# A change to a kernel

A Trainium2 kernel in Tile. Each change is traced through the code before it is run; then its result is given, and at the end why.

## The inputs

From the reference program:

~~~python
kernel_name = 'mk_decoder_postln_d1_seqx_r8_1fca56'
~~~

The reference program's inputs, by name, type and shape:

~~~text
x: float32 [32, 64, 512]
ctx_4096: float32 [32, 64, 512]
L0_attn_freqs_cos: float32 [1, 64]
L0_attn_freqs_sin: float32 [1, 64]
L0_attn_wq: float32 [4096, 512]
L0_attn_wk: float32 [1024, 512]
L0_attn_wv: float32 [1024, 512]
L0_attn_wo: float32 [512, 4096]
L0_attn_k_cache: float32 [128, 32, 8, 128]
L0_attn_v_cache: float32 [128, 32, 8, 128]
L0_attn_block_idx: int32 [16]
L0_xattn_Wq: float32 [512, 4096]
L0_xattn_bq: float32 [4096]
L0_xattn_Wkv: float32 [512, 2048]
L0_xattn_bkv: float32 [2048]
L0_xattn_Wo: float32 [4096, 512]
L0_xattn_bo: float32 [512]
L0_ffn_W: float32 [512, 512]
L0_ffn_b: float32 [512]
L0_ffn_A: float32 [8, 512, 16]
L0_ffn_B: float32 [8, 16, 512]
L0_ffn_p_scores: float32 [8]
~~~

## The kernel

This version passes the check below. Parts that the changes do not touch are left out, as marked.

~~~python
import math
from contextlib import ExitStack
import concourse.bass as bass
import concourse.tile as tile
from concourse import mybir
from concourse.masks import make_identity
from concourse._compat import with_exitstack
F32 = mybir.dt.float32
I32 = mybir.dt.int32
AF = mybir.ActivationFunctionType
ALU = mybir.AluOpType
AX = mybir.AxisListType
PSUM = bass.MemoryType.PSUM
P = 128
DIM = 512
NH, NKV, HD = 32, 8, 128
REP = NH // NKV
NT = 2048
SEQ = 64
TB = 512
NTB = NT // TB
TPB = TB // P
NC = DIM // P
# ... lines 24 to 28 left out
SQ = 32
NQD = P // SQ
NBK = NKEY // SQ
# ... lines 32 to 36 left out
NE, RANK = 8, 16
# ... lines 38 to 72 left out
):
# ... lines 74 to 76 left out
    small = ctx.enter_context(tc.tile_pool(name="small", bufs=4))
    big = ctx.enter_context(tc.tile_pool(name="big", bufs=1))
    dram = ctx.enter_context(tc.tile_pool(name="dram", bufs=1, space=bass.MemoryType.DRAM))
# ... lines 80 to 85 left out
    acc = [act.tile([P, TPB, DIM], F32, tag=f"acc{b}", name=f"acc{b}") for b in range(NTB)]
    xT = []
    rooms = act.tile([P, 2, NC, TB], F32, name="xT")
    wqs = act.tile([P, 7, 2, 256], F32, name="wq")
# ... lines 90 to 92 left out
    def load_features(dst, src, tb, queue=nc.sync):
# ... lines 94 to 103 left out
    psum = []
    special = {}
    def bank(shape, name, tag=None):
        if tag in special:
            v = special[tag]
            return v.rearrange("p (a b) -> p a b", a=shape[1])
        return psum[-1].tile(shape, F32, tag=tag or "ps", name=name)
    def transpose_rows(src, dst, j, name, tag=None, eng=None):
# ... lines 112 to 114 left out
        eng = eng or (nc.vector.tensor_copy if j % 2 else nc.scalar.copy)
        eng(dst[:, :, j * P : (j + 1) * P], pt)
    def transpose_block(tb, name, tags):
        for j in range(TPB):
            transpose_rows(acc[tb][:, j, :], xT[tb], j, f"{name}_{tb}_{j}", tags[j])
    def turn_rows(src, room, j):
        nc.vector.transpose(room[:, :, :, j], src.rearrange("p (b f) -> p b f", f=SQ))
    def move_rows(room, dst):
        blocks = room.rearrange("f (c r) t j -> f r c (t j)", r=NQD)
        for a in range(NQD):
            for r in range(NQD):
                nc.sync.dma_start(
                    out=dst[r * SQ : (r + 1) * SQ, :, a * P : (a + 1) * P],
                    in_=blocks[a * SQ : (a + 1) * SQ, r, :, :],
                )
    def layernorm(tb, name):
        for part in layernorm_parts(tb, name):
            part()
    def layernorm_parts(tb, name, by_act=False):
# ... lines 134 to 136 left out
        def stats():
            for j in range(TPB):
                st = small.tile([P, 6], F32, tag="st", name=f"st_{name}_{tb}_{j}")
                nc.vector.bn_stats(st, a[:, j, :])
                nc.vector.bn_aggr(mv[:, j, :], st)
            nc.vector.tensor_scalar_add(rstd, mv[:, :, 1], LN_EPS)
            nc.scalar.activation(rstd, rstd, AF.Sqrt)
        def scale():
# ... lines 145 to 150 left out
        def scale_by_act():
            nc.vector.reciprocal(rstd, rstd)
            shift = small.tile([P, TPB], F32, tag="shift", name=f"shift_{name}_{tb}")
            nc.vector.scalar_tensor_tensor(shift, mv[:, :, 0], -1.0, rstd, ALU.mult, ALU.mult)
            for j in range(TPB):
                nc.scalar.activation(
                    a[:, j, :], a[:, j, :], AF.Identity, bias=shift[:, j : j + 1],
                    scale=rstd[:, j : j + 1],
                )
        return stats, scale_by_act if by_act else scale
    def layernorm_tile(tb, j, name):
        a = acc[tb][:, j, :]
        st = small.tile([P, 6], F32, tag="st", name=f"st_{name}_{tb}_{j}")
# ... lines 164 to 200 left out
    def load_right(src, name, eng, queue=nc.sync, first=None, held=None):
# ... lines 202 to 225 left out
    def token_sums(src, name, eng, pool=big, tag="tx"):
        b = {(i, j): src[:, quarter(i, j)[0], quarter(i, j)[1]]
             for i in range(2) for j in range(2)}
        t = {i: txs[:, i - 1, :, :] if tag == "tx" else
             pool.tile([P, 2, HF], F32, tag=f"{tag}{i}", name=f"{name}_{i}")
             for i in range(1, 5)}
        right_sums(eng, b[0, 0], b[0, 1], b[1, 0], b[1, 1], t)
        return {1: b[0, 0], 2: b[1, 0], 3: b[1, 1], 4: t[4], 5: t[1], 6: t[2], 7: t[3]}
    def output_tiles(name):
        return [big.tile([P, 2, TB], F32, tag=f"oT{j}", name=f"{name}_{j}") for j in range(2)]
    def output_sums(o, name, fourth_last=True):
        a = {(i, j): o[j][:, :, i * HF : (i + 1) * HF] for i in range(2) for j in range(2)}
        t = {i: big.tile([P, 2, HF], F32, tag=f"so{i}", name=f"{name}_{i}") for i in range(1, 5)}
        sub = ALU.subtract
# ... lines 240 to 247 left out
    class Product:
# ... lines 249 to 252 left out
        def read(self):
            while self.reads:
                self.reads.pop(0)()
        def mul(self, b, i, first=False):
# ... lines 257 to 266 left out
    class Queries(Product):
        def __init__(self, left, right, qT, name, tags, bias=None):
# ... lines 269 to 271 left out
            self.bias = bias
            self.early = False
        def final(self, y, i, j):
            c = self.c[i, j]
            if self.bias is None:
                nc.vector.tensor_tensor(c, y, c, ALU.add)
                return
            for m in range(2):
                nc.vector.scalar_tensor_tensor(
                    c[:, m, :], y[:, m, :], self.bias[2 * i + m], c[:, m, :], ALU.add, ALU.add
                )
        def step(self, i):
            c = self.c
            assert not self.reads
            if i == 1:
                nc.scalar.copy(c[1, 0], self.mul("x", 1, True))
            elif i == 2:
                x = self.mul("x", 2)
                if self.bias is None:
                    nc.scalar.copy(c[0, 0], x)
                else:
                    for m in range(2):
                        nc.scalar.activation(
                            c[0, 0][:, m, :], x[:, m, :], AF.Identity, bias=self.bias[m]
                        )
            elif i == 6:
                y = self.mul("y", 6, True)
                self.reads.append(lambda: nc.vector.tensor_tensor(c[0, 1], y, c[1, 0], ALU.add))
            elif i == 7:
                y = self.mul("y", 7)
                k = c[1, 1] if self.early else c[1, 0]
                self.reads.append(lambda: nc.vector.tensor_tensor(c[1, 1], y, k, ALU.add))
            elif i == 4:
                y = self.mul("y", 4)
                self.reads.append(lambda: self.final(y, 1, 0))
            elif i == 5 and self.early:
                z = self.mul("z", 5, True)
                self.reads.append(lambda: nc.vector.tensor_tensor(c[1, 1], z, c[1, 0], ALU.add))
            elif i == 5:
                z = self.mul("z", 5, True)
                self.corner = lambda: self.final(z, 1, 1)
            elif i == 3:
                z = self.mul("z", 3)
                self.reads.append(lambda: self.final(z, 0, 1))
    SETS = ((1, 5, 7, 6), (2, 4, 3))
    LEFT = {1: 0, 5: 1, 2: 2, 4: 3, 7: 4, 6: 5, 3: 6}
    RIGHT = {1: 0, 5: 1, 2: 2, 3: 3, 7: 4, 6: 5, 4: 6}
    DEEP_ORDER = (1, 5, 6, 2, 7, 3, 4)
    def inner_block(r, kc, nc_):
        v = r.rearrange("p (k kc) (m mc n) -> p k kc m mc n", kc=2, m=2, mc=2)
# ... lines 322 to 333 stand in the diff
            if left:
                tt(todo, p[4], p[0], p[1], sub)
                tt(todo, p[1], p[1], p[3], add)
                tt(todo, p[5], p[1], p[0], sub)
            else:
                tt(todo, p[4], p[3], p[1], sub)
                tt(todo, p[1], p[1], p[0], sub)
                tt(todo, p[5], p[3], p[1], sub)
# ... lines 342 to 358 stand in the diff
        outer(second, b)
        return first, second
    class DeepQueries:
        def __init__(self, left, right, d, qT, bias, name, tags):
            self.left, self.right, self.d, self.bias = left, right, d, bias
            self.name, self.tags = name, tags
            self.qT, self.q = qT, qT.rearrange("p (o i) (u v n) -> p o i u v n", i=2, u=2, v=2)
            self.banks, self.reads = {}, []
        def read(self):
            while self.reads:
                self.reads.pop(0)()
        def step(self, s, i):
            assert not self.reads
            js = SETS[s]
# ... lines 373 to 380 stand in the diff
                    start=(first and j == 0), stop=(j == len(js) - 1), skip_group_check=True,
                )
            o = o[:, : len(js), :]
            c = [self.d[:, 4 * s : 4 * s + len(js), k, :] for k in range(4)]
            def add(dst, y, k):
                self.reads.append(lambda: nc.vector.tensor_tensor(dst, y, k, ALU.add))
            if i == 1:
                nc.scalar.copy(c[2], o)
            elif i == 6:
# ... lines 390 to 396 stand in the diff
                add(c[0], o, c[2])
            elif i == 3:
                add(c[1], o, c[1])
        def post(self, s):
            d, g, add = self.d, nc.gpsimd, ALU.add
            if s == 0:
                d1, d5, d7, d6 = (d[:, k, :, :] for k in range(4))
                g.tensor_tensor(d6, d1, d6, add)
# ... lines 405 to 427 stand in the diff
            self.acc = acc[tb]
            self.c = {(i, j): acc[tb][:, quarter(i, j)[0], quarter(i, j)[1]]
                      for i in range(2) for j in range(2)}
        def add(self, y, i, j):
            c = self.c[i, j]
            self.reads.append(lambda: nc.vector.tensor_tensor(c, y, c, ALU.add))
        def step(self, i):
            assert not self.reads
            if i == 1:
                x = self.mul("x", 1, True)
                self.add(x, 0, 1)
                rest = self.acc[:, 2:, :].rearrange("p m (k n) -> p m k n", k=2)
                self.reads.append(lambda: nc.vector.tensor_tensor(
                    rest, x[:, :, None, :].to_broadcast([P, 2, 2, HF]), rest, ALU.add
                ))
            elif i == 2:
                self.add(self.mul("x", 2), 0, 0)
            elif i == 6:
                self.add(self.mul("y", 6, True), 0, 1)
            elif i == 7:
                self.add(self.mul("y", 7), 1, 1)
            elif i == 4:
                self.add(self.mul("y", 4), 1, 0)
            elif i == 5:
                self.add(self.mul("z", 5, True), 1, 1)
            elif i == 3:
                self.add(self.mul("z", 3), 0, 1)
    class KeysValues(Product):
        def __init__(self, left, right, c, bias, name, tags):
            super().__init__(left, right, name, tags)
            self.c, self.bias = c, bias
        def mul(self, b, i, first=False):
            if first:
                self.banks[b] = bank([P, 2, HF], f"{self.name}{b}", self.tags[b])
            o, w, t = self.banks[b], self.left[i], self.right[i]
            for k in range(2):
                nc.tensor.matmul(
                    o[:, 0, :], w[:, k, :HD], t[:, k, :], start=(first and k == 0),
# ... lines 466 to 474 left out
        def copy(self, dst, src, i):
            nc.scalar.activation(dst[:, 0, :], src[:, 0, :], AF.Identity, bias=self.bias[i])
            nc.scalar.copy(dst[:, 1, :], src[:, 1, :])
        def add(self, dst, a, b):
            self.reads.append(lambda: nc.vector.tensor_tensor(dst, a, b, ALU.add))
        def step(self, i):
            c = self.c
            assert not self.reads
            if i == 1:
                x = self.mul("x", 1, True)
                self.copy(c[0, 1], x, 0)
                self.copy(c[1, 0], x, 1)
            elif i == 2:
                self.copy(c[0, 0], self.mul("x", 2), 0)
            elif i == 6:
                y = self.mul("y", 6, True)
                self.add(c[0, 1], y, c[0, 1])
            elif i == 5:
                self.z = self.mul("z", 5, True)
            elif i == 7:
                y = self.mul("y", 7)
                self.add(c[1, 1], y, c[1, 0])
                self.add(c[1, 1], self.z, c[1, 1])
            elif i == 4:
                y = self.mul("y", 4)
                self.add(c[1, 0], y, c[1, 0])
            elif i == 3:
                z = self.mul("z", 3)
                self.add(c[0, 1], z, c[0, 1])
# ... lines 504 to 506 left out
    def kv_left_parts(gp, pre):
        w = operands(pre, f"xwkv{gp}")
        s21 = w[5]
        loads = []
        for dst, (k, m) in ((w[1], (0, 0)), (w[2], (1, 0)), (w[4], (1, 1)), (s21, (0, 1))):
            for i in range(2):
                c0 = (i * NKV + 2 * gp + m) * HD
                loads.append(lambda dst=dst, k=k, i=i, c0=c0: nc.sync.dma_start(
                    out=dst[:, :, i * HD : (i + 1) * HD],
                    in_=xwkv[k * HF : (k + 1) * HF, c0 : c0 + HD].rearrange(
                        "(c p) n -> p c n", p=P
                    ),
                ))
        return w, loads, lambda: left_sums(
            nc.gpsimd, w[1], w[2], s21, w[4], {1: w[5], 2: w[6], 3: w[7], 4: w[3]}
        )
    def load_kv_left(gp, pre):
        w, loads, sums = kv_left_parts(gp, pre)
        for load in loads:
            load()
        sums()
        return w
    def keys_values(gp, tb, tiles, tags):
        c = {(i, j): tiles[i][:, j, :, :] for i in range(2) for j in range(2)}
        bias = [bk[:, 2 * gp + i : 2 * gp + i + 1] for i in range(2)]
# ... lines 532 to 535 left out
    kvw, encT, encR = {}, {}, {}
    later = []
    with ExitStack() as ph:
        kv = ph.enter_context(tc.tile_pool(name="kv", bufs=2))
        kc = ph.enter_context(tc.tile_pool(name="kc", bufs=1))
        psum.append(ph.enter_context(tc.tile_pool(name="sps", bufs=1, space=PSUM)))
        sc = ph.enter_context(tc.tile_pool(name="sc", bufs=2, space=PSUM))
        sb = ph.enter_context(tc.tile_pool(name="sa", bufs=2))
        begin = ExitStack()
        begin.enter_context(tc.manual_schedule(engines={
            mybir.EngineType.PE, mybir.EngineType.DVE, mybir.EngineType.Pool,
            mybir.EngineType.Activation, mybir.EngineType.SP,
        }))
# ... lines 549 to 657 left out
        units = [(g, tb, h) for g in range(NKV) for tb in range(NTB) for h in range(REP)]
        qTs, Ts, pTs, oTs, pos, ps_ = {}, {}, {}, {}, {}, {}
        def scores(n, i):
# ... lines 661 to 672 left out
            nc.scalar.activation(
                p.rearrange("q (a k) -> q a k", a=2), s[:, :, :HALF], AF.Exp,
                bias=nmax, accum_out=den,
# ... lines 676 to 689 left out
        def turn(n, i):
# ... lines 691 to 693 left out
        def move(n, ranges=range(NQD), queue=nc.sync):
            if n // 2 not in pTs:
                pTs[n // 2] = sb.tile([P, NQD, NPC, P], F32, tag="pT", name=f"pT{n // 2}")
            for r in ranges:
                b0, nb, c0 = MOVES[n % 2][r]
                for a in range(NQD):
                    queue.dma_start(
                        out=pTs[n // 2][r * SQ : (r + 1) * SQ, a, c0 : c0 + nb, :],
                        in_=Ts[n][a * SQ : (a + 1) * SQ, b0 : b0 + nb, :, :].rearrange(
                            "p b t k -> p b (t k)"
                        ),
                    )
# ... lines 706 to 717 left out
        def shared_values(n):
# ... lines 719 to 731 left out
            if h == REP - 1:
                left = output_sums(oTs.pop(b), f"so{g}_{tb}")
                pjs[b] = Projection(left, wo_cur[g], tb, f"w{g}_{tb}", {k: "w" for k in "xyz"})
        wq_cur, wo_cur, tok, qrs, pjs, reads = {}, {}, {}, {}, {}, []
        wo_next = {}
        ORDER = (1, 2, 6, 7, 4, 5, 3)
        N = len(units)
        NB = N // REP
# ... lines 740 to 742 left out
        def start_queries(b, tags):
            g, tb, _ = units[b * REP]
            qTs[b] = big.tile([P, REP, TB], F32, tag="qT", name=f"qT{g}_{tb}", bufs=2)
            qrs[b] = Queries(wq_cur[g], tok.pop(b), qTs[b], f"q{g}_{tb}", tags)
        def q_step(n):
            b = n // REP + 1
            if b < NB:
                if b not in qrs:
                    start_queries(b, {"x": "q", "y": "w" if b == 1 else "q", "z": "q"})
                    qrs[b].todo = list((1, 2, 6, 5, 7, 3, 4) if b == 1 else ORDER)
                    qrs[b].early = b == 1
                i = qrs[b].todo.pop(0)
                qrs[b].step(i)
                reads.append(qrs[b].read)
                if i in (5, 7) and not qrs[b].early and not {5, 7} & set(qrs[b].todo):
                    reads.append(qrs[b].corner)
        def w_step(b):
            if not 0 <= b < NB:
                return
            pj = pjs[b]
# ... lines 763 to 791 left out
        sub = ALU.subtract
# ... lines 793 to 815 left out
        first = qrs[0]
# ... lines 817 to 841 left out
        ph.enter_context(tc.manual_schedule(engines={
            mybir.EngineType.PE, mybir.EngineType.DVE, mybir.EngineType.Activation
        }))
        short = {0, 1, 2, *range(N - REP, N - 1)}
        gathers = {4: 0, 5: 1, 6: 2, 8: 3}
        for n in range(N):
# ... lines 848 to 866 left out
            if n >= N - REP:
                if n == N - REP:
                    encT[0] = big.tile([P, NC, TB], F32, tag="qT", name="encT0", bufs=2)
# ... lines 870 to 875 left out
            steps = {0: "qwqw", 1: "qw q", 2: "wqwq", 3: "w qw"}[h]
            def step(place):
                if n < REP:
                    i = {(0, 0): 7, (0, 2): 4}.get((n, place))
                    if i:
                        last_products(i)
                        if i == 4:
                            token_sums(xTs[1], "tx1", nc.gpsimd)
                    elif (n, place) in ((0, 1), (0, 3), (1, 0), (1, 1), (1, 2), (2, 0), (2, 2)):
                        q_step(n)
                elif steps[place] == "q":
                    q_step(n)
                elif steps[place] == "w":
                    w_step(b - 2 if h < 2 else b - 1)
                flush()
# ... lines 891 to 922 left out
        encT[1] = big.tile([P, NC, TB], F32, tag="qT", name="encT1", bufs=2)
        load_pieces(encT[1], encT_in, 1, *range(NC))
        room = sb.tile([P, NBK, TPB, SQ], F32, tag="T", name="kvroom")
        room = room.rearrange("p b t k -> p (b t k)")
# ... lines 927 to 939 left out
        values(N - 2, 0, NKT)
# ... lines 941 to 946 left out
        values(N - 1, 0, NKT)
        shared_values(N - 1)
        pj = pjs[NB - 1]
        pj.tags = {"x": "w", "y": "po0", "z": "q"}
        pj.step(1)
        pj.read()
        kv_step(4)
        pj.step(2)
        pj.read()
        kv_step(3)
        store_kv(0, 0, tiles)
        encR[1] = token_sums(encT[1], "te1", nc.gpsimd, tag="so")
        for i in (6, 5, 7, 3, 4):
            pj.step(i)
            pj.read()
        psum.pop()
    with ExitStack() as ph:
        cb = ph.enter_context(tc.tile_pool(name="cb", bufs=1))
        bq = cb.tile([P, NH], F32, name="bq")
        bo = cb.tile([P, DIM], F32, name="bo")
        nc.scalar.dma_start(out=bq, in_=xbq)
        nc.scalar.dma_start(out=bo, in_=xbo.partition_broadcast(P))
        bz = cb.tile([P, DIM], F32, name="bz")
        pe = cb.tile([P, 1], F32, name="pe")
        wo_cur = {}
        flat = "p a b c -> p (a b c)"
        wl = (
            wqs.rearrange(flat).rearrange("p (j i n) -> p j i n", j=4, i=7),
            cb.tile([P, 3, 7, P], F32, name="wlb"),
        )
        tl = (
            rooms.rearrange(flat)[:, : 28 * P].rearrange("p (j i n) -> p j i n", j=4, i=7),
            cb.tile([P, 3, 7, P], F32, name="tlb"),
        )
        raw = txs.rearrange(flat).rearrange("p (c n) -> p c n", c=NC)
        d_in = cb.tile([P, 7, 4, P], F32, name="d_in")
        kv_room = cb.tile([P, 2, 2, 2, HF], F32, name="kv_room")
        raw0 = kv_room.rearrange("p a b c n -> p (a b c n)").rearrange("p (c n) -> p c n", c=NC)
        tl_all = [[dram.tile([P, n, 7, P], F32, name=f"tl{tb}_{n}") for n in (4, 3)]
                  for tb in range(NTB)]
# ... lines 987 to 996 stand in the diff
                )
            return parts
        def run(todo, count=None):
            for _ in range(len(todo) if count is None else min(count, len(todo))):
                todo.pop(0)()
        def deep_queries(n, tags):
# ... lines 1003 to 1011 stand in the diff
            nc.sync.dma_start(out=kvs[n], in_=kv_all[g][tb])
        held = []
        def load_xo(g):
            wo_cur[g] = load_right(
                xwo[g * REP * HD : (g + 1) * REP * HD, :], f"xwo{g}", nc.gpsimd, held=held
            )
# ... lines 1018 to 1049 stand in the diff
                for s in range(2):
                    for group in ((1, 5), (6, 2), (7,), (3, 4)):
                        for i in group:
# ... lines 1053 to 1064 stand in the diff
                pr = keys_values(gp, tb, tiles, {z: f"{z}{k % 2}" for z in "xyz"})
                q = queries(tb - 2, 1 - k % 2) if gp == 3 and tb >= 2 else None
                if q:
                    next(q)
                for i in KV_ORDER:
                    pr.step(i)
# ... lines 1071 to 1098 stand in the diff
        XYZ = {k: f"w{k}" for k in "xyz"}
        QS = [{"x": "qx", "z": "qz", "w": "qy"}, {"x": "qy", "z": "qz", "w": "qx"}]
        def scores(n):
            for pr in range(2):
                g, tb = units[n]
                s = sc.tile([P, 2 * REP, SEQ], F32, tag="sc", name=f"sx{g}_{tb}_{pr}")
                for i in range(2):
                    for h in range(REP):
                        for b in range(2):
                            c0 = i * P + b * SEQ
                            nc.tensor.matmul(
                                s[b * SEQ : (b + 1) * SEQ, i * REP + h, :],
                                qTs[n][:, h, pr * HF + c0 : pr * HF + c0 + SEQ],
# ... lines 1112 to 1117 left out
        def exponentials(n, pr):
            g, tb = units[n]
            s = ss.pop((n, pr))
            shape = [P, 2 * REP, SEQ]
            es[pr] = e = sb.tile(shape, F32, tag="e", name=f"ex{g}_{tb}_{pr}")
            nc.vector.tensor_tensor(e, s, mxs[pr][:, :, None].to_broadcast(shape), ALU.subtract)
            nc.scalar.activation(e, e, AF.Exp, scale=SCALE)
        def denominators(n, pr):
            dens[pr] = den = small.tile([P, 2 * REP], F32, tag="xden", name=f"denx{n}_{pr}")
            nc.vector.tensor_reduce(den, es[pr], AX.X, ALU.add)
        def weights(n, pr):
# ... lines 1129 to 1133 left out
        def turn(n, pr):
            g, tb = units[n]
            if pr == 0:
                Ts[n] = sb.tile([P, 2, TPB * REP, SQ], F32, tag="T", name=f"Tx{g}_{tb}", bufs=1)
# ... lines 1138 to 1141 left out
        def move(n):
            g, tb = units[n]
            T = Ts.pop(n)
            pT = sb.tile([P, 2, TPB * REP * SQ], F32, tag="pT", name=f"pTx{g}_{tb}", bufs=1)
            for b in range(2):
                for k in range(2):
                    for a in range(2):
                        o, i = b * SEQ + k * SQ, b * SEQ + a * SQ
                        nc.sync.dma_start(
                            out=pT[o : o + SQ, a, :],
                            in_=T[i : i + SQ, k, :, :].rearrange("p r j -> p (r j)"),
                        )
            pTs[n] = pT
        def attend(n):
            g, tb = units[n]
            oTs[n] = output_tiles(f"oTx{g}_{tb}")
            o5 = [o.rearrange("d h (q t b k) -> d t b h k q", t=TPB, b=2, q=TPB) for o in oTs[n]]
            po = {}
            for pr in range(2):
                for b in range(2):
                    name = f"pox{g}_{tb}_{pr}_{b}"
                    po[pr, b] = bank([P, 2, REP * SEQ], name, ("qy", "wz", "wx", "wy")[2 * pr + b])
# ... lines 1164 to 1175 left out
            bias = bv[:, g : g + 1]
            for pr in range(2):
                for j in range(2):
                    for b in range(2):
                        for i in range(2):
                            dst = o5[j][:, 2 * pr + i, b, :, :, :]
                            src = po[pr, b][:, i, j * HF // 2 : (j + 1) * HF // 2].rearrange(
                                "d (h k q) -> d h k q", h=2, q=TPB
                            )
                            if b == 0:
                                nc.scalar.activation(dst, src, AF.Identity, bias=bias)
                            else:
                                nc.vector.tensor_scalar(dst, src, bias, None, ALU.add)
            if 0 < n < N - 1:
                load_kv(n + 1)
            left = output_sums(oTs.pop(n), f"sox{g}_{tb}", False)
# ... lines 1192 to 1217 stand in the diff
                turns.append(lambda j=j: turn_rows(acc[tb][:, j, :], room, j))
            turns.append(lambda: move_rows(room, xT[tb]))
        def a_turn():
            if turns:
                turns.pop(0)()
# ... lines 1223 to 1233 stand in the diff
                nc.scalar.dma_start(
                    out=pe[e * RANK : (e + 1) * RANK, :],
                    in_=fp[e : e + 1].partition_broadcast(RANK),
                )
            ffn_w.extend((wf, af, bm))
        def feed_forward(tb, between=None):
            wf, af, bm = ffn_w
            pu = sc.tile([P, TB], F32, tag="sc", name=f"pu{tb}")
            for c in range(NC):
                nc.tensor.matmul(
                    pu, af[:, c, :], xT[tb][:, c, :], start=(c == 0), stop=(c == NC - 1)
                )
            uT = sb.tile([P, TB], F32, tag="uT", name=f"uT{tb}")
            nc.vector.tensor_scalar(uT, pu, pe, None, ALU.mult)
            for i in range(TPB):
                if between and i == TPB - 1:
                    between()
                u = f"{tb}_{i}"
                cols = slice(i, None, TPB) if tb < 2 else slice(i * P, (i + 1) * P)
                a = acc[tb][:, i, :]
                pz = bank([P, DIM], f"pz{u}", (("qx", "qz") * 2 if tb < 2 else FREE)[i])
                pm = bank([P, DIM], f"pm{u}", ("qy", "wz" if tb > 1 else "wx")[i % 2])
                for c in range(NC):
                    nc.tensor.matmul(
                        pz, xT[tb][:, c, cols], wf[:, c, :], start=(c == 0), stop=(c == NC - 1)
                    )
                    if c == (NC - 1 if i == 0 else 1):
                        nc.tensor.matmul(pm, uT[:, cols], bm, start=True, stop=True)
                nrm = small.tile([P, 2], F32, tag="nrm", name=f"nrm{u}")
                sqm = sb.tile([P, DIM], F32, tag="en", name=f"sqm{u}", bufs=3)
                nc.scalar.activation(sqm, pm, AF.Square, accum_out=nrm[:, 1:2])
                z = sb.tile([P, DIM], F32, tag="en", name=f"z{u}", bufs=3)
                nc.vector.tensor_tensor(z, pz, bz, ALU.add)
                sqz = sb.tile([P, DIM], F32, tag="en", name=f"sqz{u}", bufs=3)
                nc.scalar.activation(sqz, z, AF.Square, scale=CLAMP, accum_out=nrm[:, 0:1])
# ... lines 1269 to 1275 left out
                layernorm_tile(tb, i, "f")
                nc.sync.dma_start(out=rows(out, tb)[:, i, :], in_=a)
        FREE = ("qx", "qz", "wx", "wy")
        ffn_w, turns = [], []
        N = len(units)
        load_kv(0)
        units_order = ExitStack()
        units_order.enter_context(tc.manual_schedule(engines={
            mybir.EngineType.PE, mybir.EngineType.Pool, mybir.EngineType.DVE
        }))
        def parts(n, *made):
# ... lines 1287 to 1336 stand in the diff
            else:
# ... lines 1338 to 1386 stand in the diff
        scales.pop(0)()
        feed_forward(2, later.pop(0))
        feed_forward(3)
def kernel(**inputs):
    import numpy as np
    import concourse.bacc as bacc
    from concourse.bass_utils import run_bass_kernel_spmd
    g = {k: np.asarray(a) for k, a in inputs.items()}
    laid = {
        "x": g["x"].reshape(NT, DIM),
        "xT": g["x"].reshape(NTB, P, TPB, DIM).transpose(3, 0, 2, 1).reshape(DIM, NT),
        "encT": g["ctx_4096"].reshape(NT, DIM).T,
# ... lines 1399 to 1406 left out
        "k_cache": g["L0_attn_k_cache"].reshape(NBLK * BLOCK, NKV * HD),
        "v_cache": g["L0_attn_v_cache"].reshape(NBLK * BLOCK, NKV * HD),
# ... lines 1409 to 1412 left out
        "xbk": g["L0_xattn_bkv"][: NKV * HD].reshape(NKV, HD).T,
        "xbv": g["L0_xattn_bkv"][NKV * HD :].reshape(NKV, HD).T,
# ... lines 1415 to 1418 left out
        "fa": g["L0_ffn_A"].transpose(1, 0, 2).reshape(DIM, NE * RANK),
        "fbm": g["L0_ffn_B"].reshape(NE * RANK, DIM),
# ... lines 1421 to 1424 left out
    arrays, args = {}, []
    for name, a in laid.items():
        a = np.ascontiguousarray(a)
        arrays[f"in_{name}"] = a
        args.append(
            nc.dram_tensor(f"in_{name}", a.shape, mybir.dt.from_np(a.dtype), kind="ExternalInput").ap()
        )
    args.append(nc.dram_tensor("out_0", (NT, DIM), F32, kind="ExternalOutput").ap())
    with tile.TileContext(nc) as tc:
        decoder_layer(tc, *args)
    r = run_bass_kernel_spmd(nc, [arrays], core_ids=[0])
    return r.results[0]["out_0"].reshape(g["x"].shape)
~~~

## The check

Each version is built for the chip and then run in the instruction-level simulator with its race detector on. The run must end, and the outputs must be finite and agree with the reference within bounds. A version can fail by a data race, a semaphore race, a deadlock, NaN or inf, wrong values, a read of memory that it has not written, or a refusal by the build. The simulator fills memory that was never written with NaN and refuses most reads of bytes that still belong to an earlier tile. Tile gives a tile its slot at its first write; tiles of one tag take their slots in the order in which the code first writes them, while other ready work may be reordered; a deadlock over slots is found when the kernel is built.

## Change 1, to the kernel above

~~~diff
--- before.py
+++ after.py
@@ -322,12 +322,12 @@
         return v[:, :, kc, :, nc_, :]
     def slot(a, j):
         return a[:, j, 0:4, :].rearrange("p (k m) n -> p k m n", k=2)
-    def deep_parts(eng, r, a, b, left, lead):
+    def deep_parts(eng, r, a, b, left):
         sub, add = ALU.subtract, ALU.add
         r11, r21 = inner_block(r, 0, 0), inner_block(r, 1, 0)
         r12, r22 = inner_block(r, 0, 1), inner_block(r, 1, 1)
         first, second = [], []
-        def tt(todo, *args, eng=eng):
+        def tt(todo, *args):
             todo.append(lambda: eng.tensor_tensor(*args))
         def outer(todo, o):
             p = [o[:, :, i, :] for i in range(7)]
@@ -342,17 +342,16 @@
             tt(todo, p[6], p[2], p[5], sub)
         first.append(lambda: nc.scalar.copy(slot(a, 0), r11))
         if left:
-            tt(first, slot(a, 1), r12, r22, add, eng=lead)
-            tt(first, slot(a, 3), slot(a, 1), r11, sub, eng=lead)
-            tt(first, slot(a, 2), r11, r12, sub, eng=lead)
-            tt(first, r12, r21, slot(a, 3), sub)
+            tt(first, slot(a, 2), r11, r12, sub)
+            tt(first, slot(a, 1), r12, r22, add)
+            tt(first, slot(a, 3), slot(a, 1), r11, sub)
             last = (r21, r22, r12)
         else:
-            tt(first, slot(a, 1), r12, r11, sub, eng=lead)
-            tt(first, slot(a, 3), r22, slot(a, 1), sub, eng=lead)
-            tt(first, slot(a, 2), r22, r12, sub, eng=lead)
-            tt(first, r12, r21, slot(a, 3), sub)
+            tt(first, slot(a, 2), r22, r12, sub)
+            tt(first, slot(a, 1), r12, r11, sub)
+            tt(first, slot(a, 3), r22, slot(a, 1), sub)
             last = (r21, r12, r22)
+        tt(first, r12, r21, slot(a, 3), sub)
         outer(first, a)
         for j, v in enumerate(last):
             second.append(lambda j=j, v=v: nc.scalar.copy(slot(b, j), v))
@@ -373,8 +372,8 @@
             b = {1: "x", 6: "x", 7: "x", 4: "x", 5: "z", 3: "z", 2: "w"}[i]
             first = i in (1, 5, 2)
             if first:
-                self.banks[b] = bank([P, 4, P], f"{self.name}{b}{s}", self.tags[s][b])
-            o = self.banks[b]
+                self.banks[s, b] = bank([P, 4, P], f"{self.name}{b}{s}", self.tags[s][b])
+            o = self.banks[s, b]
             for j in range(len(js)):
                 nc.tensor.matmul(
                     o[:, j, :], self.left[s][:, j, LEFT[i], :], self.right[s][:, j, RIGHT[i], :],
@@ -390,7 +389,7 @@
                 nc.scalar.copy(c[1], o)
             elif i == 7:
                 nc.scalar.copy(c[3], o)
-                add(c[3], self.banks["z"][:, : len(js), :], c[3])
+                add(c[3], self.banks[s, "z"][:, : len(js), :], c[3])
             elif i == 4:
                 nc.scalar.copy(c[2], o)
             elif i == 2:
@@ -405,23 +404,22 @@
                 g.tensor_tensor(d7, d6, d7, add)
                 self.final(d7, d5, 1, 1)
                 g.tensor_tensor(d5, d6, d5, add)
+                return []
             else:
                 d1, d5, d7 = (d[:, k, :, :] for k in range(3))
                 d2, d4, d3 = (d[:, 4 + k, :, :] for k in range(3))
                 self.final(d7, d4, 1, 0)
-                self.shift(1)
                 self.final(d1, d2, 0, 0)
                 self.final(d5, d3, 0, 1)
-                self.shift(0)
+                return [lambda h=h: self.shift(h) for h in (1, 3, 0, 2)]
         def final(self, x, y, i, v):
             nc.gpsimd.tensor_tensor(
                 self.q[:, :, i, :, v, :], x.rearrange("p (o u) n -> p o u n", o=2),
                 y.rearrange("p (o u) n -> p o u n", o=2), ALU.add,
             )
-        def shift(self, i):
-            for h in (i, i + 2):
-                q = self.qT[:, h, :]
-                nc.scalar.activation(q, q, AF.Identity, bias=self.bias[h])
+        def shift(self, h):
+            q = self.qT[:, h, :]
+            nc.scalar.activation(q, q, AF.Identity, bias=self.bias[h])
     class Projection(Product):
         def __init__(self, left, right, tb, name, tags):
             super().__init__(left, right, name, tags)
@@ -987,10 +985,10 @@
         def load_xq(g, dst=raw):
             src = xwq[:, g * REP * HD : (g + 1) * REP * HD]
             nc.sync.dma_start(out=dst, in_=src.rearrange("(c p) n -> p c n", p=P))
-        def weight_parts(lead=nc.vector, r=raw):
-            return deep_parts(nc.gpsimd, r, wl[0], wl[1], True, lead)
-        def token_parts(tb, lead=nc.vector, r=raw):
-            parts = deep_parts(nc.gpsimd, r, tl[0], tl[1], False, lead)
+        def weight_parts(r=raw):
+            return deep_parts(nc.gpsimd, r, wl[0], wl[1], True)
+        def token_parts(tb, r):
+            parts = deep_parts(nc.gpsimd, r, tl[0], tl[1], False)
             for i in range(2):
                 parts[i].append(
                     lambda i=i: nc.gpsimd.dma_start(out=tl_all[tb][i], in_=tl[i])
@@ -1003,9 +1001,13 @@
             g, tb = divmod(n, NTB)
             qTs[n] = big.tile([P, REP, TB], F32, tag="qT", name=f"qTx{g}_{tb}", bufs=2)
             bias = [bq[:, hh : hh + 1] for hh in range(g * REP, (g + 1) * REP)]
-            return DeepQueries(wl, tl, d_in, qTs[n], bias, f"qx{g}_{tb}", tags)
+            d = d_in if n < 2 or n % 2 else d_2
+            return DeepQueries(wl, tl, d, qTs[n], bias, f"qx{g}_{tb}", tags)
         units = [(g, tb) for g in range(NKV) for tb in range(NTB)]
         qTs, kvs, ss, Ts, pTs, oTs, pjs = {}, {}, {}, {}, {}, {}, {}
+        def next_operands(n, s):
+            if n < len(units):
+                nc.sync.dma_start(out=tl[s], in_=tl_all[n % NTB][s])
         def load_kv(n):
             g, tb = units[n]
             kvs[n] = kv_room[:, n % 2, :, :, :]
@@ -1018,32 +1020,46 @@
         with ExitStack() as st:
             ke = st.enter_context(tc.tile_pool(name="ke", bufs=1))
             psum.append(st.enter_context(tc.tile_pool(name="kps", bufs=1, space=PSUM)))
-            st.enter_context(tc.manual_schedule(
-                engines={mybir.EngineType.PE, mybir.EngineType.DVE}
-            ))
+            st.enter_context(tc.manual_schedule(engines={
+                mybir.EngineType.PE, mybir.EngineType.DVE, mybir.EngineType.Pool
+            }))
             for tb in range(2, NTB):
                 encT[tb] = ke.tile([P, NC, TB], F32, tag=f"encT{tb}", name=f"encT{tb}")
                 load_features(encT[tb], encT_in, tb)
-            kvw[1] = load_kv_left(1, "wo")
-            fill = []
-            def add_bias(tb):
-                for j in range(TPB):
-                    a = acc[tb][:, j, :]
-                    nc.gpsimd.tensor_tensor(a, a, bo, ALU.add)
+            kvw[1], loads, left_ready = kv_left_parts(1, "wo")
+            run(loads)
+            def add_bias(tb, j):
+                for a in (acc[tb][:, j, :], acc[tb][:, j + 1, :]):
+                    nc.vector.tensor_tensor(a, a, bo, ALU.add)
+            def context_sums(tb):
+                encR[tb] = token_sums(encT[tb], f"te{tb}", nc.gpsimd, ke, f"te{tb}_")
+            def all_parts(lists):
+                for part in lists:
+                    run(part)
             pairs = [(gp, tb) for gp in range(NKV // 2) for tb in range(NTB)][1:]
             room = d_in.rearrange(flat)[:, : NC * TB].rearrange(
                 "p (b k j) -> p b k j", b=DIM // SQ, k=SQ
             )
-            pause = lambda: None
-            for tb in (1, 2, 3, 0):
+            fill = {}
+            def place(step, todo, long=False):
+                while step in fill or long and step % 7 not in (1, 3, 6):
+                    step += 1
+                fill[step] = [todo]
+                return step + 1
+            for k, tb in enumerate((1, 2, 3, 0)):
                 stats, scale = layernorm_parts(tb, "a")
-                fill += [pause, stats, pause, scale]
-                fill += [lambda tb=tb, j=j: turn_rows(acc[tb][:, j, :], room, j)
-                         for j in range(TPB)]
-                fill.append(lambda: move_rows(room, raw0))
-                fill += [pause, lambda tb=tb: add_bias(tb), pause]
-                fill.append(lambda tb=tb: [run(p) for p in token_parts(tb, nc.gpsimd, raw0)])
-                fill += [pause] * 4
+                i = place(17 * k, stats, True)
+                i = place(i + 1, scale, True)
+                for j in range(TPB):
+                    i = place(i, lambda tb=tb, j=j: turn_rows(acc[tb][:, j, :], room, j))
+                fill[i - 1].append(lambda: move_rows(room, raw0))
+                fill.setdefault(i + 5, []).append(
+                    lambda tb=tb: all_parts(token_parts(tb, raw0))
+                )
+                for j in (0, 2):
+                    while i in fill:
+                        i += 1
+                    fill[i] = [lambda tb=tb, j=j: add_bias(tb, j)]
             def queries(n, p):
                 x, y, z = (f"{b}{p}" for b in "xyz")
                 q = deep_queries(n, [{"x": x, "z": z, "w": y}, {"x": y, "z": z, "w": x}])
@@ -1053,12 +1069,11 @@
                             q.step(s, i)
                             q.read()
                         if i == 4:
-                            q.post(s)
-                            if n == 0:
-                                nc.sync.dma_start(out=tl[s], in_=tl_all[1][s])
-                            else:
-                                nc.sync.dma_start(out=tl[s], in_=tl_all[2][s])
+                            run(q.post(s))
+                            next_operands(n + 1, s)
                         yield
+            context_sums(2)
+            step = 0
             for k, (gp, tb) in enumerate(pairs):
                 tiles = [ke.tile([P, 2, 2, HF], F32, tag=f"c{i}", name=f"c{gp}_{tb}_{i}", bufs=2)
                          for i in range(2)]
@@ -1071,28 +1086,25 @@
                     pr.read()
                     if q:
                         next(q, None)
-                    if fill:
-                        fill.pop(0)()
-                if gp == 0 and tb < NTB - 1:
-                    encR[tb + 1] = token_sums(
-                        encT[tb + 1], f"te{tb + 1}", nc.gpsimd, ke, f"te{tb + 1}_"
-                    )
+                    run(fill.pop(step, []))
+                    step += 1
                 store_kv(gp, tb, tiles)
+                if (gp, tb) == (0, 1):
+                    context_sums(3)
+                    left_ready()
                 if tb == NTB - 1 and gp < 2:
                     kvw[gp + 2] = load_kv_left(gp + 2, ("wq", "wo")[gp])
                 if tb == NTB - 1 and gp == 2:
                     load_xq(0, raw0)
-                    for part in weight_parts(nc.gpsimd, raw0):
-                        run(part)
+                    all_parts(weight_parts(raw0))
                 if gp == 3 and tb == 2:
                     load_xq(1)
                     for n in range(2):
                         load_kv(n)
             assert not fill
-            load_xo(0)
             psum.pop()
         sb = ph.enter_context(tc.tile_pool(name="xa", bufs=2))
-        cb2 = ph.enter_context(tc.tile_pool(name="cb2", bufs=1))
+        d_2 = sb.tile([P, 7, 4, P], F32, name="d_2", bufs=1)
         psum.append(ph.enter_context(tc.tile_pool(name="xps", bufs=1, space=PSUM)))
         sc = ph.enter_context(tc.tile_pool(name="xsc", bufs=2, space=PSUM))
         NPR = TPB // 2
@@ -1192,26 +1204,22 @@
             run(held)
             pjs[n] = Projection(left, wo_cur[g], tb, f"wx{g}_{tb}", XYZ)
             del pTs[n], kvs[n]
-        def project(n, *steps):
+        def projected(n):
             g, tb = units[n]
-            for i in steps:
-                pjs[n].step(i)
-                pjs[n].read()
-            if steps[-1] == 4:
-                del pjs[n]
-                if g == NKV - 1:
-                    stats, scale = layernorm_parts(tb, "x", by_act=True)
-                    if tb == 0:
-                        due.append(stats)
-                    else:
-                        stats()
-                    scales.append(scale)
-                    xT.append((raw, wqs.rearrange(flat)[:, : NC * TB].rearrange(
-                        "p (c n) -> p c n", c=NC), rooms[:, 0, :, :], rooms[:, 1, :, :])[tb])
-                    if tb < 2:
-                        later.append(lambda: turn_block(tb))
-                    else:
-                        later.append(lambda: transpose_block(tb, "x2", FREE))
+            del pjs[n]
+            if g == NKV - 1:
+                stats, scale = layernorm_parts(tb, "x", by_act=True)
+                if tb == 0:
+                    due.append(stats)
+                else:
+                    stats()
+                scales.append(scale)
+                xT.append((raw, wqs.rearrange(flat)[:, : NC * TB].rearrange(
+                    "p (c n) -> p c n", c=NC), rooms[:, 0, :, :], rooms[:, 1, :, :])[tb])
+                if tb < 2:
+                    later.append(lambda: turn_block(tb))
+                else:
+                    later.append(lambda: transpose_block(tb, "x2", FREE))
         def turn_block(tb):
             room = sb.tile([P, DIM // SQ, SQ, TPB], F32, tag="room", name=f"room2_{tb}", bufs=1)
             for j in range(TPB):
@@ -1223,11 +1231,12 @@
                 if len(turns) == 1:
                     turns.pop(0)()
         def load_ffn():
-            wf = cb2.tile([P, NC, DIM], F32, name="wf")
+            wlb, tlb = (t[1].rearrange("p j i n -> p (j i n)") for t in (wl, tl))
+            wf = wlb[:, : NC * DIM].rearrange("p (c n) -> p c n", c=NC)
             nc.sync.dma_start(out=wf, in_=wT.rearrange("(c p) n -> p c n", p=P))
-            af = cb2.tile([P, NC, NE * RANK], F32, name="af")
+            af = wlb[:, NC * DIM : NC * (DIM + P)].rearrange("p (c n) -> p c n", c=NC)
             nc.sync.dma_start(out=af, in_=fa.rearrange("(c p) n -> p c n", p=P))
-            bm = cb2.tile([P, DIM], F32, name="bm")
+            bm = tlb[:, :DIM]
             nc.sync.dma_start(out=bm, in_=fbm)
             nc.scalar.dma_start(out=bz, in_=fb.partition_broadcast(P))
             for e in range(NE):
@@ -1287,50 +1296,48 @@
             for part, pr in made:
                 if n < N:
                     part(n, pr)
-        due, prep = [], []
+        due, prep, shifts = [], [], []
         mxs, es, dens, scales = {}, {}, {}, []
-        def next_operands(n, s):
-            if n < N:
-                nc.sync.dma_start(out=tl[s], in_=tl_all[n % NTB][s])
         def norm_parts():
             run(due)
             run(scales)
             run(later)
         LAST = N - 1
+        SKIP = N - NTB - 2
         for n in range(N + 1):
             if n == LAST:
                 units_order.close()
                 ph.enter_context(tc.manual_schedule(
                     engines={mybir.EngineType.PE, mybir.EngineType.Pool}
                 ))
-            m = n + 2
-            if m < N:
-                qn = deep_queries(m, QS)
-            elif n == N - 2:
-                m = LAST
-            sets = [0] * (m < N) + [1] * (m < LAST)
-            if n == N - 2:
-                sets = [1]
-            split = n == 1
-            delayed = []
-            def q_set(k, *products):
-                if m <= LAST and k < len(sets):
-                    for i in products:
-                        qn.step(sets[k], i)
-                        qn.read()
-                    if products[-1] == 4:
-                        qn.post(sets[k])
-                        next_operands(m + 1, sets[k])
-                        if prep:
-                            run(prep.pop(0))
+            m = n + 2 if n < SKIP else n + 1 if SKIP < n < LAST else None
+            if m:
+                qn = deep_queries(m, QS if n else [QS[0], {"x": "wx", "z": "wz", "w": "wy"}])
+            def q_step(s, *products):
+                for i in products if m else ():
+                    qn.step(s, i)
+                    qn.read()
+            def q_sums(s):
+                if not m:
+                    return
+                shifts.extend(qn.post(s))
+                if m == n + 1:
+                    run(shifts)
+                next_operands(m + 1, s)
+                if prep:
+                    run(prep.pop(0))
             def w(i):
                 if n == 0:
                     return
-                if split:
-                    delayed.append(i)
-                    return
-                project(n - 1, i)
-            if n > 0 and not split:
+                pj = pjs[n - 1]
+                pj.step(i)
+                pj.reads.pop(0)()
+                if i == 4:
+                    projected(n - 1)
+            def w_rest():
+                if n:
+                    pjs[n - 1].read()
+            if n > 1:
                 attend(n - 1)
             if n < N:
                 scores(n)
@@ -1338,49 +1345,78 @@
                 norm_parts()
                 feed_forward(1)
             parts(n, (largest, 0), (largest, 1), (exponentials, 0), (exponentials, 1))
-            if m < N and m % NTB == NTB - 1 and m // NTB + 1 < NKV:
+            if n == LAST:
+                load_ffn()
+                norm_parts()
+            if n == 0:
+                load_xo(0)
+                run(held)
+                for i in (1, 5, 6):
+                    q_step(0, i)
+                    q_step(1, i)
+                parts(n, (denominators, 0), (denominators, 1))
+                q_step(0, 2)
+                q_step(1, 2)
+                parts(n, (weights, 0))
+                q_step(0, 7)
+                q_step(1, 7)
+                parts(n, (weights, 1))
+                run(shifts)
+                q_step(0, 4)
+                q_step(1, 4)
+                parts(n, (turn, 0), (turn, 1))
+                move(n)
+                q_step(0, 3)
+                q_sums(0)
+                q_step(1, 3)
+                q_sums(1)
+                continue
+            if m and m % NTB == NTB - 1 and m // NTB + 1 < NKV:
                 prep[:] = weight_parts()
-            if n == LAST:
-                norm_parts()
-            q_set(0, 1, 5, 6)
+            q_step(0, 1, 5, 6)
             run(due)
             parts(n, (denominators, 0), (denominators, 1))
-            q_set(0, 2)
+            q_step(0, 2, 7)
             parts(n, (weights, 0))
-            q_set(0, 7)
+            run(shifts)
             run(scales)
             run(later)
-            w(1)
-            a_turn()
-            q_set(0, 3, 4)
-            if split:
-                attend(n - 1)
-            parts(n, (weights, 1))
-            q_set(1, 1, 5)
-            parts(n, (turn, 0), (turn, 1))
+            if n == 1:
+                attend(0)
+                q_step(0, 3, 4)
+                q_sums(0)
+                q_step(1, 1, 5)
+                w(1)
+                w_rest()
+                q_step(1, 6)
+            else:
+                w(1)
+                a_turn()
+                q_step(0, 3)
+                w_rest()
+                q_step(0, 4)
+                q_sums(0)
+                q_step(1, 1, 5)
+            parts(n, (weights, 1), (turn, 0), (turn, 1))
             if n < N:
                 move(n)
             w(2)
             a_turn()
-            q_set(1, 6)
+            if n > 1:
+                q_step(1, 6)
+            q_step(1, 2, 7)
             w(6)
             a_turn()
-            q_set(1, 2, 7)
+            q_step(1, 3, 4)
+            q_sums(1)
             w(5)
             a_turn()
-            q_set(1, 3, 4)
             w(7)
             w(3)
             w(4)
-            for i in delayed:
-                project(n - 1, i)
-            if 0 < n < N:
-                g, tb = units[n]
-                if tb == 0:
-                    load_xo(g)
-                    if g == NKV - 1:
-                        load_ffn()
-            if m < N and m % NTB == 0 and 1 < m // NTB + 1 < NKV:
+            if n < N and units[n][1] == 0:
+                load_xo(units[n][0])
+            if m and m % NTB == 0 and 1 < m // NTB + 1 < NKV:
                 load_xq(m // NTB + 1)
             if n == LAST:
                 feed_forward(0)
~~~

### Trace

1. The diff in order.
 - `deep_parts`: loses `lead`; all sums go to `eng` (Pool), reordered. Touches `wl`, `tl`, `raw`/`raw0`.
 - `DeepQueries`: banks keyed `[s, b]`; `post(1)` returns four `shift` lambdas, `post(0)` returns `[]`.
 - `weight_parts`/`token_parts`: new signatures.
 - `deep_queries`: picks `d_in` or `d_2`; `next_operands` moves up.
 - KV phase: Pool joins the manual order; `kvw[1]` loads are split from the sums; fill becomes a step dictionary; `add_bias` moves to DVE; `context_sums` is new; `load_xo(0)` leaves.
 - Pools: `cb2` goes, `d_2` comes (tag bufs=1).
 - `project` becomes `projected`, `w`, `w_rest`.
 - `load_ffn`: uses views of `wl[1]` and `tl[1]`.
 - Main loop: new `m`, a separate n=0 body, an n=1 branch, deferred shifts.

2. `deep_parts`. Does a reordered sum read `r12` after it is overwritten? Left: slot 2 = r11−r12, slot 1 = r12+r22, slot 3 = slot1−r11, and only then `tt(first, r12, r21, slot(a, 3), sub)`. Right: slot 2 = r22−r12, slot 1 = r12−r11, slot 3 = r22−slot1, then r12. Values match the old form. All operands are SBUF, legal for Pool.

3. Fill table. k=0: stats 1, scale 3, turns 4–7 with the move on 7, bias 8 and 9, token parts at 8+5=13. k=1: 17, 20, 21–24, bias 25 and 26, parts 30. k=2: 34, 36, 37–40, bias 41 and 42, parts 46. k=3: 52 (51%7=2), 55, 56–59, bias 60 and 61, parts 65. Nothing collides. The loop has 15 pairs of 7 steps = 105, so `assert not fill` holds. Is bias ever added before the turn reads `acc`? 8 follows 7, and 60 follows 59. Is `raw0` overwritten before its parts are traced? The moves at 24, 40, 59 follow the parts at 13, 30, 46; `load_xq(0, raw0)` comes after pair 10, step 76, later than 65. `room` aliases `d_in`, which queries first write at pair 13, step 91. Token order 1, 2, 3, 0 leaves unit 0's operands in `tl`.

4. KV operands. `context_sums(2)` precedes the loop; (0,2) is its first reader. `context_sums(3)` and `left_ready()` run after (0,1), before (0,3) and (1,0). `run(loads)` fills `kvw[1]` earlier. Each read has an earlier write in code order.

5. `next_operands` and closures. `units` is reassigned before it is called. Unit 0 loads `tl_all[1]`, unit 1 loads `tl_all[2]`, as before. `d_2` is created after the KV phase, but `d_in if n < 2 or n % 2 else d_2` does not touch the name for n=0 and 1. Unit 2 takes `d_2`, 3 `d_in`, 4 `d_2`.

6. n=0: m=2, two sets interleaved. Set 0 uses qx, qz, qy; set 1 wx, wz, wy; six tags, each one bank of 4·128·4 = 2048 B, plus two for `sc`: eight banks. Would the old key have mixed the sets? Yes, and `self.banks[s, b]` parts them. Product order 1,5,6,2,7,4,3: step 2 reads `c[2]` holding product 1, before step 4 rewrites it. Step 7 reads z with product 5 only, before step 3 accumulates into it. The sets use d rows 0–3 and 4–6. `post(1)` follows both. A start flag is raised only on j=0 of a first product, so the bank is cleared once and its column blocks can share it, as the Trainium skill's PSUM page allows.

7. n=1. Set 0's products 1,5,6,2,7 use qx, qz, qy; qy's last read is traced before `attend(0)` takes qy, wz, wx, wy. Then 3 and 4 finish qz and qx. Set 1's x takes qy after the attention output was copied out, its z takes qz after product 3, and its w takes qx after product 4. `w(1)` takes wx, also copied out. No slot is claimed ahead of its former reader in code order, so no cycle. `move(1)` follows `attend(0)`, so the single `pT` slot is free.

8. `w` and `step`'s `assert not self.reads`. Projection step 1 appends two reads; `w(1)` pops one and `w_rest()` the other. At n=1 it follows directly; otherwise after `q_step(0, 3)`, still before `w(2)`, which would accumulate into x. Steps 2,6,5,7,3,4 append one each and pop one. The late broadcast read of x thus sees product 1 alone.

9. m over the loop. N=32, LAST=31, SKIP=26. n=0..25 give m=2..27; n=26 gives None; n=27..30 give 28..31; n=31, 32 None. Each unit 2..31 comes once. Is a shift missed around the gap? Shifts of m=27 are queued at n=25 and run at n=26 because `run(shifts)` is unconditional there; scores(27) follows. For m=28..31 `q_sums` runs them at once. n=0's are queued after that iteration's `run(shifts)` and run at n=1, before scores(2). `qT` has two slots: qTs[n+2] is written after scores(n) is traced.

10. Weights. `prep` at m=3 (n=1) writes `wl[0]` in `q_sums(0)` after all set-0 products, `wl[1]` after set 1. m=27 prepares group 7. `load_xq` fires at m=4..24, after the group before was prepared. For n=0 the `continue` skips only tests that m=2 would fail. `load_xo(0)` with `run(held)` precedes attend(0); `load_right` is left out, and its result is first needed at n=1.

11. `load_ffn` now at n=31. `wlb` flat has 3·7·128 = 2688 columns; wf takes 2048, af 2048..2560. bm takes 512 of tlb. Is `wl[1]` still read? Its last product is m=31 at n=30, and `next_operands(32, s)` is suppressed. Views belong to the same tiles, so Tile orders the load after those reads. First FFN use is `feed_forward(0)` at the end of n=31.

12. Norms and turns. `projected(28)` at n=29 queues stats, scale and turn; n=30 runs them, and its four `a_turn` calls empty the five entries, since the fourth also pops the move. `turn_block(1)` writes `wqs`, which is `wl[0]`; it is run by `norm_parts` at n=31, after the last query at n=30. `rooms` is written for tb 2 at n=32. `scales.pop(0)` and `later.pop(0)` at the end find tb 3's entries.

13. Space. `d_2` is 7·4·128·4 = 14336 B; `cb2` held 8192+2048+2048 = 12288 B. Growth is 2048 B per partition; the total cannot be formed, as several tiles are left out.

14. Weighing. No fault was found. The riskiest access is the load of wf over `wl[1]`, closed by the last product at n=30 and Tile's tracking of that tile. Next is the interleaved n=0, closed by `self.banks[s, b]`. The remaining doubt is the 2 KiB growth and unseen `load_right`. The forecast is a pass.

Verdict before the run: it passes the check (chance of passing: 84 in 100).

### Result

The version passed the check.

## Why change 1 passed

A near version read memory that it had not written, or went out of bounds:

~~~text
RuntimeError: Attempt to read data for psum tensor qx0_2z1_14342 (id: 913) accessed memory that's potentially conflicting with
  - qx0_1x0_14110 (line 110, id: 899)
~~~

From that version to this one:

~~~diff
--- before.py
+++ after.py
@@ -373,6 +373,6 @@
             first = i in (1, 5, 2)
             if first:
-                self.banks[b] = bank([P, 4, P], f"{self.name}{b}{s}", self.tags[s][b])
-            o = self.banks[b]
+                self.banks[s, b] = bank([P, 4, P], f"{self.name}{b}{s}", self.tags[s][b])
+            o = self.banks[s, b]
             for j in range(len(js)):
                 nc.tensor.matmul(
@@ -390,5 +390,5 @@
             elif i == 7:
                 nc.scalar.copy(c[3], o)
-                add(c[3], self.banks["z"][:, : len(js), :], c[3])
+                add(c[3], self.banks[s, "z"][:, : len(js), :], c[3])
             elif i == 4:
                 nc.scalar.copy(c[2], o)
~~~

The easiest place to break was the n=0 body, where the two sets of one `DeepQueries` object alternate. Set 0 opens z on `qz`, then set 1 opens its own z on `wz`. Later `q_step(0, 7)` reads z back from `self.banks`. `self.banks[s, "z"]` keeps that read on set 0's tile.

With the near version's `self.banks[b]`, `q_step(1, 5)` replaces the "z" entry. Set 0's step 7 then adds `self.banks["z"][:, : len(js), :]` with `len(js)` = 4, but the entry is set 1's tile, whose matmuls wrote only three blocks, since `SETS[1]` is (2, 4, 3). The fourth block still holds an earlier tile's bytes. The message agrees: it names a read of `qx0_2z1` (unit 2, bank z, set 1) over `qx0_1x0`, unit 1's x tile from the earlier phase. It does not name the instruction; that read is the likely one. Set 0's product 6 would also have gone into set 1's x bank.

The rule, from the code, is that an entry read back later must be keyed by set once sets interleave; the refusal itself is in the message. Earlier code finished one set before opening the next.

On a chip. No chip run of this version is shown, and a pass in the simulator leaves that open.

The trace in hindsight. The forecast was right. Step 6 decided it: it asked whether the old key would mix the sets and closed on `self.banks[s, b]`, though without noting that set 1's tile has three written blocks against four read. Step 10 is false in "skips only tests that m=2 would fail": the `continue` also skips `if n < N and units[n][1] == 0`, which n=0 satisfies; the body's own `load_xo(0)` stands in for it. The pass settles the doubts over the 2048 B growth and over `load_right`, whose lines are left out. The count of 105 in step 3 rested on `KV_ORDER`, also left out.

To carry over. When a change interleaves two passes over an object that stores tiles in a dictionary, check that every entry read back later is keyed by pass, and compare how many blocks each pass writes with how many the reader takes.
